# Input plus binarized 3x3 convolution of its group-normalized signs

A Trainium2 kernel in raw Bass, and a series of changes to it. Each change is traced through the code, then its result is given.

The kernel adds to x a 3x3 convolution of sign(x minus group mean) with sign(W); dividing by the positive deviation does not alter a sign. Each of 8 images is cut into 24 chunks of 16 rows. SP streams chunks through a 32-slot `ring`, DVE sums each image's chunks one image ahead, and a PE matmul with `group_matrix` turns those sums into group totals that ScalarE scales into `minus_mean`. ScalarE writes signs into `win_b` and copies three row blocks into `win_a`, GpSimd and DVE supply the rows above and below, PE convolves into two alternating PSUM tensors, and DVE adds the result onto the ring slot before SP stores it. Counting semaphores order everything, with `added` starting at 2 and `convolved` at 4 so that the first chunks find free buffers.

## The reference

~~~python
import numpy as np
import jax
import jax.numpy as jnp
def _softmax(x, axis=-1):
    return jax.nn.softmax(x, axis=axis)
def _gelu(x):
    return jax.nn.gelu(x, approximate=True)
def _silu(x):
    return jax.nn.silu(x)
def _sigmoid(x):
    return jax.nn.sigmoid(x)
def _layernorm(x, axis=-1, eps=1e-5):
    m = jnp.mean(x, axis=axis, keepdims=True)
    v = jnp.var(x, axis=axis, keepdims=True)
    return (x - m) / jnp.sqrt(v + eps)
def _scatter_add(tgt, idx, src, axis=0):
    return tgt.at[idx].add(src)
def _segment_sum(src, seg, n):
    return jax.ops.segment_sum(src, seg, n)
kernel_name = 'mk_conv_preact_d1_conv_nchw32_f22e5e'
def setup_inputs(seed: int = 0):
    np.random.seed(seed)
    _w = jnp.asarray
    def _rec_inputs():
        import jax
        import jax.numpy as jnp
        _gk = jax.random.key(seed)
        x = -9.26e-05 + 0.9999 * jax.random.normal(jax.random.fold_in(_gk, 1), (8, 32, 384, 384), jnp.float32)
        return x
    x = _rec_inputs()
    def _L0_conv_setup():
        import jax, jax.numpy as jnp
        import numpy as np
        from jax import lax
        def ste_sign(t):
            return t + lax.stop_gradient(jnp.sign(t) - t)
        key = jax.random.key(seed)
        kx, kw = jax.random.split(key)
        x = jax.random.normal(kx, (8, 32, 384, 384), dtype=jnp.float32)
        W = jax.random.normal(kw, (32, 32, 3, 3), dtype=jnp.float32)
        return {'x': x, 'W': W}
    _L0_conv_all = _L0_conv_setup()
    _L0_conv_in = {k: v for k, v in _L0_conv_all.items() if k in ('W', )}
    del _L0_conv_all
    return {
        "x": x,
        "L0_conv_W": _L0_conv_in["W"],
    }
def reference(x, L0_conv_W):
    import jax
    import jax.numpy as jnp
    def _L0_conv_ref(x, W):
        import jax, jax.numpy as jnp
        import numpy as np
        from jax import lax
        def ste_sign(t):
            return t + lax.stop_gradient(jnp.sign(t) - t)
        xb = ste_sign(x)
        wb = ste_sign(W)
        out = lax.conv_general_dilated(xb, wb, window_strides=(1, 1), padding=[(1, 1), (1, 1)], dimension_numbers=('NCHW', 'OIHW', 'NCHW'))
        return out
    def _gn(v, G=16, eps=1e-5):
        B_, C_, H_, W_ = v.shape
        g = v.reshape(B_, G, C_ // G, H_, W_)
        m = jnp.mean(g, axis=(2, 3, 4), keepdims=True)
        s = jnp.var(g, axis=(2, 3, 4), keepdims=True)
        return ((g - m) / jnp.sqrt(s + eps)).reshape(v.shape)
    def _ln_c(v, eps=1e-6):
        m = jnp.mean(v, axis=1, keepdims=True)
        s = jnp.var(v, axis=1, keepdims=True)
        return (v - m) / jnp.sqrt(s + eps)
    def _ln_t(v, eps=1e-5):
        m = jnp.mean(v, axis=-1, keepdims=True)
        s = jnp.var(v, axis=-1, keepdims=True)
        return (v - m) / jnp.sqrt(s + eps)
    def _to_tokens(v):
        B_, C_, H_, W_ = v.shape
        return v.reshape(B_, C_, H_ * W_).transpose(0, 2, 1)
    def _from_tokens(t, like):
        B_, C_, H_, W_ = like.shape
        return t.transpose(0, 2, 1).reshape(B_, C_, H_, W_)
    x = x + _L0_conv_ref(_gn(x), L0_conv_W)
    return x
_drawn_inputs = setup_inputs
def setup_inputs(seed=0):
    import zlib
    import numpy as np
    out = dict(_drawn_inputs(seed))
    spreads = {}
    factors = {}
    for name, (base, spread) in spreads.items():
        noise = np.random.default_rng([zlib.crc32(name.encode()), seed]).standard_normal(out[name].shape)
        drawn = base * np.exp(spread * noise) if base else spread * noise
        out[name] = jnp.asarray(drawn.astype(out[name].dtype))
    for name, factor in factors.items():
        out[name] = (out[name] * factor).astype(out[name].dtype)
    return out
~~~

## The kernel

This version passes the check below.

~~~python
from contextlib import ExitStack
import numpy as np
import concourse.bass as bass
from concourse import mybir
BATCH, CH, H, W = 8, 32, 384, 384
GROUP_CH = 2
TAPS = 3
ROWS = 128 // CH
BLOCKS = 4
CHUNKS = H // (ROWS * BLOCKS)
FREE = BLOCKS * W
TOTAL = BATCH * CHUNKS
UNROLL = 4
GROUPS = CHUNKS // UNROLL
RING = 32
RING_GROUPS = RING // UNROLL
LOAD_LAG = 2
WINDOWS = UNROLL
LEAD = 3
SETS = 2
BANK = 512
PITCH = W + 4
TILE = 64
MEAN_AT = 2
WINDOW_ROWS = ((0, 1, 2, -1), (4, 1, 2, 3))
OUT_ROWS = ((0, 1), (2, 3))
def build(nc, x, weights, same_group, out):
    F32, BF16, I32 = mybir.dt.float32, mybir.dt.bfloat16, mybir.dt.int32
    ACT, ALU, AX = mybir.ActivationFunctionType, mybir.AluOpType, mybir.AxisListType
    with ExitStack() as stack:
        sbuf = lambda name, shape, dt: stack.enter_context(nc.sbuf_tensor(name, shape, dt))
        sem = lambda name: stack.enter_context(nc.semaphore(name))
        ring = sbuf("ring", [128, RING, FREE], F32)
        win_a = sbuf("win_a", [128, WINDOWS * BLOCKS, PITCH], BF16)
        win_b = sbuf("win_b", [128, WINDOWS * BLOCKS, PITCH], BF16)
        raw_weights = sbuf("raw_weights", [128, 2 * TAPS * TILE], F32)
        sign_weights = sbuf("sign_weights", [128, 2 * TAPS * TILE], BF16)
        group_matrix = sbuf("group_matrix", [128, 128], F32)
        chunk_sums = sbuf("chunk_sums", [128, CHUNKS], F32)
        image_sum = sbuf("image_sum", [128, 1], F32)
        minus_mean = sbuf("minus_mean", [128, 1], F32)
        psum = [stack.enter_context(nc.psum_tensor(f"psum_{s}", [128, BLOCKS, BANK], F32)) for s in range(SETS)]
        loaded = [sem(f"loaded_{d}") for d in range(UNROLL)]
        stored = [sem(f"stored_{d}") for d in range(UNROLL)]
        constants_in = sem("constants_in")
        windows_zeroed = sem("windows_zeroed")
        summed = sem("summed")
        image_summed = sem("image_summed")
        group_summed = sem("group_summed")
        mean_taken = sem("mean_taken")
        signed = sem("signed")
        rows_copied = sem("rows_copied")
        row_above_ready = sem("row_above_ready")
        row_below_ready = sem("row_below_ready")
        convolved = sem("convolved")
        added = sem("added")
        words_a, words_b = win_a[:].bitcast(F32), win_b[:].bitcast(F32)
        r0, r3, most = slice(0, CH), slice(3 * CH, 4 * CH), slice(0, 3 * CH)
        SLOTS = WINDOWS * BLOCKS
        block = stack.enter_context(nc.Block())
        @block.sync
        def _(sp):
            def load(group, d, slot_group):
                sp.dma_start(ring[:, slot_group * UNROLL + d, :], x[group * UNROLL + d]).then_inc(loaded[d], 16)
            sp.dma_start(raw_weights[:], weights).then_inc(constants_in, 16)
            sp.dma_start(group_matrix[:], same_group).then_inc(constants_in, 16)
            def standing_alone(*waits):
                counts = [(semaphore, sp.to_reg(count)) for semaphore, count in waits]
                sp.wait_ge(constants_in, 32)
                for semaphore, count in counts:
                    sp.wait_ge(semaphore, count)
            def store(group, d):
                sp.dma_start(out[group * UNROLL + d],
                             ring[:, (group % RING_GROUPS) * UNROLL + d, :]).then_inc(stored[d], 16)
            def reload(group, d):
                standing_alone((stored[d], group * 16 + 16), (loaded[d], (group + RING_GROUPS) * 16))
                load(group + RING_GROUPS, d, group % RING_GROUPS)
            for d in range(UNROLL):
                load(0, d, 0)
            with sp.Fori(1, RING_GROUPS) as group:
                for d in range(UNROLL):
                    standing_alone((loaded[d], group * 16))
                    load(group, d, group)
            refills = BATCH * GROUPS - RING_GROUPS
            for d in range(UNROLL):
                sp.wait_ge(added, d + SETS + 1)
                store(0, d)
                if d >= LOAD_LAG:
                    sp.wait_ge(stored[d - LOAD_LAG], 16)
                    sp.wait_ge(loaded[d - LOAD_LAG], RING_GROUPS * 16)
                    load(RING_GROUPS, d - LOAD_LAG, 0)
            with sp.Fori(1, refills) as group:
                for d in range(UNROLL):
                    standing_alone((added, group * UNROLL + (d + SETS + 1)))
                    store(group, d)
                    if d >= LOAD_LAG:
                        reload(group, d - LOAD_LAG)
                    else:
                        reload(group - 1, d - LOAD_LAG + UNROLL)
            for d in range(UNROLL - LOAD_LAG, UNROLL):
                sp.wait_ge(stored[d], refills * 16)
                sp.wait_ge(loaded[d], (BATCH * GROUPS - 1) * 16)
                load(BATCH * GROUPS - 1, d, (refills - 1) % RING_GROUPS)
            with sp.Fori(refills, BATCH * GROUPS) as group:
                for d in range(UNROLL):
                    standing_alone((added, group * UNROLL + (d + SETS + 1)), (stored[d], group * 16))
                    store(group, d)
            for d in range(UNROLL):
                sp.wait_ge(stored[d], BATCH * GROUPS * 16)
        @block.vector
        def _(dve):
            def chunk_sum(group, column_group, d):
                dve.wait_ge(loaded[d], group * 16 + 16)
                nc.vector.tensor_reduce(chunk_sums[:, bass.ds(column_group * UNROLL + d, 1)],
                                        ring[:, (group % RING_GROUPS) * UNROLL + d, :],
                                        AX.X, ALU.add).then_inc(summed, 1)
            def image_total(image):
                dve.wait_ge(summed, (image + 1) * CHUNKS)
                nc.vector.tensor_reduce(image_sum[:], chunk_sums[:], AX.X, ALU.add).then_inc(image_summed, 1)
            def add(group, d):
                n = group * UNROLL + d
                slot = ring[:, (group % RING_GROUPS) * UNROLL + d, :].rearrange("p (k w) -> p k w", k=BLOCKS)
                dve.wait_ge(convolved, n + WINDOWS + 1)
                nc.vector.tensor_tensor(slot, psum[d % SETS][:, :, 0:W], slot, ALU.add).then_inc(added, 1)
            def rows_below(group, d, above=True):
                n = group * UNROLL + d
                k, end = d * BLOCKS, (d + 1) * BLOCKS
                dve.wait_ge(rows_copied, n + 1)
                if d > 0:
                    nc.vector.tensor_copy(win_b[r0, k - 1:end - 1], win_a[r0, k:end]).then_inc(row_below_ready, 1)
                else:
                    if above:
                        nc.vector.tensor_copy(win_b[r0, SLOTS - 1:SLOTS], win_a[r0, 0:1]).then_inc(row_below_ready, 1)
                    nc.vector.tensor_copy(win_b[r0, k:end - 1], win_a[r0, k + 1:end])
            def below_image():
                nc.vector.memset(win_b[r0, SLOTS - 1:SLOTS], 0).then_inc(row_below_ready, 1)
            def image(b, sum_next, sum_after):
                for d in range(LEAD):
                    rows_below(b * GROUPS, d, above=False)
                with dve.Fori(0, GROUPS - 1) as g:
                    for d in range(UNROLL):
                        if d + LEAD < UNROLL:
                            rows_below(b * GROUPS + g, d + LEAD)
                        else:
                            rows_below(b * GROUPS + g + 1, d + LEAD - UNROLL)
                        add(b * GROUPS + g, d)
                        if sum_next:
                            chunk_sum((b + 1) * GROUPS + g + 1, g + 1, d)
                if sum_next:
                    image_total(b + 1)
                    dve.wait_ge(image_summed, b + 2)
                for d in range(UNROLL):
                    if d + LEAD < UNROLL:
                        rows_below(b * GROUPS + (GROUPS - 1), d + LEAD)
                    elif d + LEAD == UNROLL:
                        below_image()
                    add(b * GROUPS + (GROUPS - 1), d)
                    if sum_after:
                        chunk_sum((b + 2) * GROUPS, 0, d)
            dve.sem_inc(added, SETS)
            with dve.Fori(0, GROUPS) as g:
                for d in range(UNROLL):
                    chunk_sum(g, g, d)
            image_total(0)
            dve.wait_ge(image_summed, 1)
            for d in range(UNROLL):
                chunk_sum(GROUPS, 0, d)
            with dve.Fori(0, BATCH - 2) as b:
                image(b, True, True)
            image(BATCH - 2, True, False)
            image(BATCH - 1, False, False)
        @block.scalar
        def _(act):
            act.wait_ge(constants_in, 32)
            nc.scalar.activation(sign_weights[:], raw_weights[:], ACT.Sign).then_inc(signed, 1)
            act.wait_ge(windows_zeroed, 1)
            with act.Fori(0, BATCH) as b:
                act.wait_ge(signed, b * CHUNKS + 1)
                act.wait_ge(group_summed, b + 1)
                nc.scalar.activation(minus_mean[:], psum[0][:, 0, 0:1], ACT.Copy,
                                     scale=-1.0 / (GROUP_CH * H * W)).then_inc(mean_taken, 1)
                act.wait_ge(mean_taken, b + 1)
                with act.Fori(0, GROUPS) as g:
                    for d in range(UNROLL):
                        n = (b * GROUPS + g) * UNROLL + d
                        act.wait_ge(convolved, n + 1)
                        slot = ring[:, ((b * GROUPS + g) % RING_GROUPS) * UNROLL + d, :]
                        nc.scalar.activation(win_b[:, d * BLOCKS:(d + 1) * BLOCKS, 1:1 + W],
                                             slot.rearrange("p (k w) -> p k w", k=BLOCKS),
                                             ACT.Sign, bias=minus_mean[:]).then_inc(signed, 1)
                        act.wait_ge(signed, n + 2)
                        nc.scalar.copy(words_a[most, d * BLOCKS:(d + 1) * BLOCKS],
                                       words_b[most, d * BLOCKS:(d + 1) * BLOCKS]).then_inc(rows_copied, 1)
        @block.gpsimd
        def _(pool):
            nc.gpsimd.memset(words_b, 0)
            nc.gpsimd.memset(words_a, 0).then_inc(windows_zeroed, 1)
            def standing_alone(*waits):
                counts = [(semaphore, pool.to_reg(count)) for semaphore, count in waits]
                pool.wait_ge(windows_zeroed, 1)
                for semaphore, count in counts:
                    pool.wait_ge(semaphore, count)
            def rows_above(group, last):
                for d in range(UNROLL):
                    n = group * UNROLL + d
                    k, end = d * BLOCKS, (d + 1) * BLOCKS
                    standing_alone((signed, n + 2), (convolved, n + WINDOWS - 2))
                    if d < UNROLL - 1:
                        nc.gpsimd.tensor_copy(words_a[r3, k + 1:end + 1], words_b[r3, k:end]).then_inc(row_above_ready, 1)
                    else:
                        if last:
                            nc.gpsimd.memset(words_a[r3, 0:1], 0)
                        else:
                            nc.gpsimd.tensor_copy(words_a[r3, 0:1], words_b[r3, end - 1:end])
                        nc.gpsimd.tensor_copy(words_a[r3, k + 1:end], words_b[r3, k:end - 1]).then_inc(row_above_ready, 1)
            with pool.Fori(0, BATCH) as b:
                with pool.Fori(0, GROUPS - 1) as g:
                    rows_above(b * GROUPS + g, False)
                rows_above(b * GROUPS + (GROUPS - 1), True)
        @block.tensor
        def _(pe):
            def group_sum(image):
                pe.wait_ge(image_summed, image + 1)
                nc.tensor.matmul(psum[0][:, 0, 0:1], group_matrix[:], image_sum[:],
                                 start=True, stop=True).then_inc(group_summed, 1)
                pe.wait_ge(mean_taken, image + 1)
            def convolve(group, d):
                n = group * UNROLL + d
                pe.wait_ge(row_above_ready, n + 1)
                pe.wait_ge(row_below_ready, n + 1)
                for k in range(BLOCKS):
                    for dx in range(TAPS):
                        for tile, window in enumerate((win_a, win_b)):
                            at = (tile * TAPS + dx) * TILE
                            done = nc.tensor.matmul(
                                psum[d % SETS][tile * TILE:(tile + 1) * TILE, k, 0:W],
                                sign_weights[:, at:at + TILE], window[:, d * BLOCKS + k, dx:dx + W],
                                start=(dx == 0), stop=(dx == TAPS - 1))
                done.then_inc(convolved, 1)
            def image(b, mean_next):
                with pe.Fori(0, GROUPS - 1) as g:
                    for d in range(UNROLL):
                        pe.wait_ge(added, (b * GROUPS + g) * UNROLL + d + 1)
                        convolve(b * GROUPS + g, d)
                for d in range(UNROLL):
                    last = b * GROUPS + (GROUPS - 1)
                    pe.wait_ge(added, last * UNROLL + d + 1)
                    if mean_next and d == MEAN_AT:
                        group_sum(b + 1)
                    convolve(last, d)
            pe.sem_inc(convolved, WINDOWS)
            pe.wait_ge(constants_in, 32)
            pe.wait_ge(signed, 1)
            group_sum(0)
            with pe.Fori(0, BATCH - 1) as b:
                image(b, True)
            image(BATCH - 1, False)
def kernel(x, L0_conv_W):
    import concourse.bacc as bacc
    from concourse.bass_utils import run_bass_kernel_spmd
    xs = np.asarray(x).reshape(BATCH, CH, CHUNKS, BLOCKS, ROWS, W).transpose(0, 2, 4, 1, 3, 5)
    xs = np.ascontiguousarray(xs).reshape(TOTAL, 128, FREE)
    w = np.asarray(L0_conv_W)
    ws = np.zeros((ROWS, CH, 2, TAPS, 2, CH), w.dtype)
    for tile in range(2):
        for i, row in enumerate(WINDOW_ROWS[tile]):
            for o, out_row in enumerate(OUT_ROWS[tile]):
                dy = row - out_row + TAPS // 2
                if 0 <= dy < TAPS:
                    ws[i, :, tile, :, o, :] = w[:, :, dy, :].transpose(1, 2, 0)
    ws = ws.reshape(128, 2 * TAPS * TILE)
    group = (np.arange(128) % CH) // GROUP_CH
    same = (group[:, None] == group[None, :]).astype(np.float32)
    nc = bacc.Bacc("TRN2", target_bir_lowering=False, num_devices=1, dynamic_dma_scratch_size=1024)
    F32 = mybir.dt.float32
    x_in = nc.dram_tensor("x_chunks", xs.shape, F32, kind="ExternalInput").ap()
    w_in = nc.dram_tensor("weights", ws.shape, F32, kind="ExternalInput").ap()
    g_in = nc.dram_tensor("same_group", same.shape, F32, kind="ExternalInput").ap()
    o_out = nc.dram_tensor("out_chunks", xs.shape, F32, kind="ExternalOutput").ap()
    build(nc, x_in, w_in, g_in, o_out)
    result = run_bass_kernel_spmd(nc, [{"x_chunks": xs, "weights": ws, "same_group": same}], core_ids=[0])
    o = np.asarray(result.results[0]["out_chunks"]).reshape(BATCH, CHUNKS, ROWS, CH, BLOCKS, W)
    return np.ascontiguousarray(o.transpose(0, 3, 1, 4, 2, 5)).reshape(BATCH, CH, H, W)
~~~

## The check

Each version is built for the chip and then run in the instruction-level simulator with its race detector on. The run must end, and the outputs must be finite and agree with the reference within bounds. A version can fail by a data race (a PSUM bank conflict among them), a semaphore race, a deadlock, NaN or inf, wrong values, a read of memory that it has not written, or a refusal by the build. The simulator fills memory that was never written with NaN and refuses most reads of bytes that still belong to an earlier tile.

## Change 1, to the kernel above

~~~diff
--- before.py
+++ after.py
@@ -21,7 +21,7 @@
 BANK = 512
 PITCH = W + 4
 TILE = 64
-MEAN_AT = 2
+MEAN_AT = 1
 WINDOW_ROWS = ((0, 1, 2, -1), (4, 1, 2, 3))
 OUT_ROWS = ((0, 1), (2, 3))
 def build(nc, x, weights, same_group, out):
@@ -54,7 +54,7 @@
         row_below_ready = sem("row_below_ready")
         convolved = sem("convolved")
         added = sem("added")
-        words_a, words_b = win_a[:].bitcast(F32), win_b[:].bitcast(F32)
+        words_a, words_b = win_a[:].bitcast(I32), win_b[:].bitcast(I32)
         r0, r3, most = slice(0, CH), slice(3 * CH, 4 * CH), slice(0, 3 * CH)
         SLOTS = WINDOWS * BLOCKS
         block = stack.enter_context(nc.Block())
@@ -143,9 +143,9 @@
                             rows_below(b * GROUPS + g, d + LEAD)
                         else:
                             rows_below(b * GROUPS + g + 1, d + LEAD - UNROLL)
-                        add(b * GROUPS + g, d)
                         if sum_next:
                             chunk_sum((b + 1) * GROUPS + g + 1, g + 1, d)
+                        add(b * GROUPS + g, d)
                 if sum_next:
                     image_total(b + 1)
                     dve.wait_ge(image_summed, b + 2)
~~~

The change lowers `MEAN_AT` from 2 to 1, views the window buffers as int32 instead of fp32 words, and issues `chunk_sum` before `add` in the main loop. Two things are to be checked: whether `psum[0]` holds no sum still awaiting its `add` when `group_sum` writes it, and whether the `loaded` count that `chunk_sum` awaits can be reached without the `add` now behind it.

In an image's last group PE runs `pe.wait_ge(added, last * UNROLL + d + 1)` before `group_sum(b + 1)`. DVE starts `added` at `SETS`, which is 2. For image 0 `last` is 5, so at d = 1 the wait is for 22, and 20 adds meet it: chunks 0 to 19. `convolve(last, 0)` has just put chunk 20 into `psum[0]`. The `add` of chunk 20 waits only for `convolved` at 25, which that convolve supplies. `group_sum` also waits for `image_summed`, but DVE issues `image_total(b + 1)` ahead of that `add`. Nothing orders the matmul writing `psum[0][:, 0, 0:1]` against the `add` reading the same bank. That is a data race, and it can replace column 0 of block 0 in chunk 20's sum.

`chunk_sum` awaits group 6b+g+7, whose slot held group 6b+g-1. SP loads chunk d of it behind no `added` wait later than the one for chunk 4(6b+g)+d-2, and DVE has already issued the add of chunk 4(6b+g)+d-1. This wait can be met, so of these two places only the PSUM one fails.

Verdict: it fails with a data race.

Result: the version failed with a data race.

~~~text
PsumBankConflict: PSUM bank conflict (core 0): DVE READ(psum_0) and the earlier PE WRITE(psum_0) both use PSUM bank 0, partitions 0-31, and nothing orders them: the earlier instruction is PE instruction #506 and engine DVE is only synchronized with PE instructions through #505. Two engines may not access one 2048-byte PSUM bank within the same 32-partition quadrant at the same time, reads included and whether or not their bytes overlap (here partitions 0-127 on PE and 0-127 on DVE): the bank is one single-ported RAM per partition and the hardware does not arbitrate. On trn2 the NEFF runs to completion and NRT reports TRAINIUM_NC_ERROR_TYPE_PSUM_COLLISION (NRT_EXEC_COMPLETED_WITH_ERR, code 1004), a colliding read can return corrupted data and a colliding Activation or DVE write is mostly dropped; measured for every pairing of a PE write, an Activation read or write and a DVE read or write in one block, clean across quadrants and across banks. Order the two with a semaphore wait, or put them on different banks. (neuron-cc's scheduler fences such pairs, in a pass concourse does not run; Tile serializes the accesses to each PSUM bank.)
[cut]
~~~

## Change 2, to the kernel above

~~~diff
--- before.py
+++ after.py
@@ -54,7 +54,7 @@
         row_below_ready = sem("row_below_ready")
         convolved = sem("convolved")
         added = sem("added")
-        words_a, words_b = win_a[:].bitcast(F32), win_b[:].bitcast(F32)
+        words_a, words_b = win_a[:].bitcast(I32), win_b[:].bitcast(I32)
         r0, r3, most = slice(0, CH), slice(3 * CH, 4 * CH), slice(0, 3 * CH)
         SLOTS = WINDOWS * BLOCKS
         block = stack.enter_context(nc.Block())
@@ -143,9 +143,9 @@
                             rows_below(b * GROUPS + g, d + LEAD)
                         else:
                             rows_below(b * GROUPS + g + 1, d + LEAD - UNROLL)
-                        add(b * GROUPS + g, d)
                         if sum_next:
                             chunk_sum((b + 1) * GROUPS + g + 1, g + 1, d)
+                        add(b * GROUPS + g, d)
                 if sum_next:
                     image_total(b + 1)
                     dve.wait_ge(image_summed, b + 2)
@@ -177,7 +177,7 @@
             with act.Fori(0, BATCH) as b:
                 act.wait_ge(signed, b * CHUNKS + 1)
                 act.wait_ge(group_summed, b + 1)
-                nc.scalar.activation(minus_mean[:], psum[0][:, 0, 0:1], ACT.Copy,
+                nc.scalar.activation(minus_mean[:], psum[MEAN_AT % SETS][:, 0, 0:1], ACT.Copy,
                                      scale=-1.0 / (GROUP_CH * H * W)).then_inc(mean_taken, 1)
                 act.wait_ge(mean_taken, b + 1)
                 with act.Fori(0, GROUPS) as g:
@@ -221,7 +221,7 @@
         def _(pe):
             def group_sum(image):
                 pe.wait_ge(image_summed, image + 1)
-                nc.tensor.matmul(psum[0][:, 0, 0:1], group_matrix[:], image_sum[:],
+                nc.tensor.matmul(psum[MEAN_AT % SETS][:, 0, 0:1], group_matrix[:], image_sum[:],
                                  start=True, stop=True).then_inc(group_summed, 1)
                 pe.wait_ge(mean_taken, image + 1)
             def convolve(group, d):
~~~

The change views the window buffers as int32 words, issues `chunk_sum` before `add` in the main loop, and indexes the mean's PSUM tensor by `MEAN_AT % SETS`. Two things are to be checked: whether the copies through `words_a` and `words_b` keep every bf16 sign pair bit for bit, and whether each `loaded` count awaited by `chunk_sum` depends only on earlier `add` calls.

Every window element is a bf16 0, 1 or -1, so each half of a word is 0x0000, 0x3F80 or 0xBF80. Each int32 word is therefore a multiple of 128 with magnitude below 2^31, and dividing by 128 leaves an integer below 2^24. The Trainium skill's page "ScalarE: Activation LUTs" gives that engine fp32 compute; such a word fits fp32's 24-bit significand exactly and converts back unchanged. The same holds for GpSimd's copies of `words_b` into `words_a`, and zero memsets have the same bytes in either view.

In the loop `chunk_sum` awaits group 6b+g+7. Group 7 is loaded up front; a later one reuses the slot of group 6b+g-1. With `LOAD_LAG` 2, SP reloads its chunk d behind no `added` wait later than the one for chunk 4(6b+g)+d-2. DVE has issued every add through chunk 4(6b+g)+d-1 by then, so no wait needs the `add` now behind it.

`MEAN_AT % SETS` is 2 % 2 = 0, so writer and reader of the mean both still name `psum[0]`.

Verdict: it passes the check.

Result: the version passed the check.

## Change 3, on top of change 2

~~~diff
--- before.py
+++ after.py
@@ -21,7 +21,7 @@
 BANK = 512
 PITCH = W + 4
 TILE = 64
-MEAN_AT = 2
+MEAN_AT = 1
 WINDOW_ROWS = ((0, 1, 2, -1), (4, 1, 2, 3))
 OUT_ROWS = ((0, 1), (2, 3))
 def build(nc, x, weights, same_group, out):
~~~

The change lowers `MEAN_AT` from 2 to 1, which moves `group_sum` one chunk earlier in an image's last group and moves the mean's PSUM tensor with it. Two things are to be checked: whether the `added` wait at that chunk covers the last `add` reading `psum[1]`, and whether ScalarE can reach its `mean_taken` increment without any `convolve` that the tensor engine holds behind it.

At d = 1 of a last group PE waits for `added` at 4·`last`+2. With the 2 given by `dve.sem_inc(added, SETS)`, that means adds through chunk 4·`last`-1, whose d was 3 and which lay in `psum[1]`. `group_sum` and the activation both index `MEAN_AT % SETS`, now 1, so the matmul writes a drained tensor and ScalarE reads the same one. Chunk 4·`last`, whose `add` may still be running, lies in `psum[0]`, in other banks. PE passes `mean_taken` before `convolve(last, 1)` overwrites `psum[1]`.

PE holds back chunk 24b+21 onward. ScalarE's last chunk of the image, 24b+23, waits for `convolved` at 24b+24; less the initial 4, that is 24b+20 convolutions, chunks through 24b+19, all ahead of the hold. `signed` is ScalarE's own count. `image_summed` comes from `image_total(b + 1)`, which DVE issues before the last group's adds and after the add of chunk 24b+19. ScalarE therefore reaches `mean_taken`, and no circle of waits closes.

Verdict: it passes the check.

Result: the version passed the check.
